# A change to a kernel

A Trainium2 kernel in raw Bass. Each change is traced through the code before it is run; then its result is given, and at the end why.

## The inputs

From the reference program:

~~~python
kernel_name = 'mk_gnn_ffn_d1_gnn_r8_6fe119'
~~~

The reference program's inputs, by name, type and shape:

~~~text
x: float32 [6250, 256]
src: int32 [200000]
dst: int32 [200000]
edge_attr_2: float32 [200000, 2]
L0_gnn_W_forward: float32 [64, 256]
L0_gnn_W_reverse: float32 [64, 256]
L0_gnn_attn_forward: float32 [1, 4, 64]
L0_ffn_gate_w: float32 [256, 16]
L0_ffn_gate_b: float32 [16]
L0_ffn_w1: float32 [16, 256, 512]
L0_ffn_b1: float32 [16, 512]
L0_ffn_w2: float32 [16, 512, 256]
L0_ffn_b2: float32 [16, 256]
L0_ffn_gamma: float32 [256]
L0_ffn_beta: float32 [256]
~~~

## The kernel

This version passes the check below. Parts that the changes do not touch are left out, as marked.

~~~python
from contextlib import ExitStack
import concourse.bass as bass
# ... lines 3 to 8 stand in the diff
ACT = mybir.ActivationFunctionType
AX = mybir.AxisListType
ds = bass.ds
P = 128
N = 6250
D = 256
HD = 64
HEADS = 4
NT = -(-N // P)
NP = NT * P
# ... lines 19 to 21 left out
TRIPLE = 3
PARTS = [0, 3] + list(range(6, NT, 6)) + [NT]
NPART = len(PARTS) - 1
assert all(p % TRIPLE == 0 for p in PARTS[:-1])
MOST = max(b - a for a, b in zip(PARTS, PARTS[1:]))
assert NG * U == NT and NG % 2 == 1
EDGES = 200000
K = 16
CHUNK = K * P
RING = 2
EARLY = 1
EARLY_SETS = 8
NCH = -(-EDGES // (CHUNK * RING)) * RING
NIT = NCH // RING
W = 16
WSH = 4
UPC = 8
# ... lines 39 to 54 stand in the diff
COLS = HD + HEADS
ROW = 2 * COLS
# ... lines 57 to 59 left out
F = 512
KC = D // P
FC = F // P
# ... lines 63 to 65 left out
NJ = (2 * N + E * (P - 1)) // P + 1
# ... lines 67 to 71 left out
SLOTS = E * CAP + P
XROW = D + 3
# ... lines 74 to 78 left out
def after(eng, sem, count):
    if isinstance(count, int) and count <= 0:
        return
    eng.wait_ge(sem, count)
# ... lines 83 to 100 left out
    step(NG - 1, 0, NG // 2)
# ... lines 102 to 108 stand in the diff
    dispatched = nc.dram_tensor("dispatched", (SLOTS, XROW), F32).ap()
    expert_rows = nc.dram_tensor("expert_rows", (2 * NP, D), F32).ap()
    with ExitStack() as whole:
        def tensors(ctx):
            def sb(name, shape, dt=F32):
                return ctx.enter_context(nc.sbuf_tensor(name, shape, dt))
            def ps(name, shape, dt=F32):
                return ctx.enter_context(nc.psum_tensor(name, shape, dt))
            def sem(name):
                return ctx.enter_context(nc.semaphore(name))
            return sb, ps, sem
        sb, _, sem = tensors(whole)
        ident = sb("ident", [P, P])
# ... lines 122 to 128 stand in the diff
        more_turns = sb("more_turns", [1, 1], I32)
        run_end = sb("run_end", [1, E], I32)
        pad_row = sb("pad_row", [P, XROW])
        sent = [sem("rows_sent0"), sem("rows_sent1")]
        shared = sb("shared", [P, max(HEADS * (NP + W), E * FC * D + R5 * KC * F + E * FC + D + E * D)])
# ... lines 134 to 142 left out
        s_x = [sem(f"x_loaded{v}") for v in range(4)]
# ... lines 144 to 148 left out
        with ExitStack() as graph:
            gsb, _, _ = tensors(graph)
            acc = shared[0:MSG, 0:HEADS * (NP + W)].rearrange("p (h n) -> p h n", h=HEADS)
            run_max = gsb("run_max", [P, K, HEADS])
            neg_shift = gsb("neg_shift", [P, 1])
# ... lines 154 to 162 left out
            constants = sem("constants3")
# ... lines 164 to 206 stand in the diff
            dst_i = dst_rel[:, :].bitcast(I32)
            attn_sb = sb("attn_sb", [HD, HEADS])
            w_all = sb("w_all", [P, KC, ROW])
            stats = sb("stats", [P, 2, MOST, 6])
# ... lines 211 to 213 left out
            x_tr = lohi[:, :, :].rearrange("p m n -> p (m n)")[:, 0:3 * 2 * D]\
# ... lines 215 to 229 stand in the diff
            lohi_c = sb("lohi_c", [P, 2, 7])
            row = [lohi[0:1, 0, :], lohi[0:1, 1, :], behind[0:1, :]]
# ... lines 232 to 235 left out
            p_xt = ps("p_xt", [P, 3, 512])
# ... lines 237 to 241 left out
            s_edge = sem("destinations_and_edge_weights_loaded")
            s_w = sem("weights_loaded")
            s_ident = sem("ident_ready")
            s_chain = sem("dve_steps")
            s_eps = sem("eps_ready")
            s_bn = sem("stats_ready")
# ... lines 248 to 253 left out
            s_tabc = [sem("table_tiles_copied_act"), sem("table_tiles_copied_dve")]
# ... lines 255 to 260 stand in the diff
            s_lohi = sem("range_steps")
            s_ten = sem("maxima_columns")
            s_tenc = sem("maxima_reduced")
            s_shift = sem("shift_value")
            s_init = sem("pool_steps")
            s_hot = sem("one_hot_sources_moved")
# ... lines 267 to 275 left out
            def copied(n):
# ... lines 277 to 306 stand in the diff
                a, b = PARTS[i], PARTS[i + 1]
                return dram[a * P:b * P, :].rearrange("(u p) d -> p u d", p=P)
# ... lines 309 to 315 stand in the diff
                                 tr.rearrange("(c p) f -> p c f", p=P)).then_inc(s_w, 16)
                sp.dma_start(attn_sb[:, :], g["attn_t"]).then_inc(s_w, 16)
                for i in range(NPART):
                    after(sp, s_x[i % 4], 16 * (i // 4))
                    load(i)
                    if i == 1:
                        sp.dma_start(hot_key[0:NF // 3, :, :].bitcast(I32),
                                     g["src_hot"].rearrange("(a b) p -> a b p", b=3)).then_inc(s_hot, 16)
# ... lines 324 to 330 stand in the diff
                    sp.dma_start(rows_of(table, i), tab[:, i % 4, 0:PARTS[i + 1] - PARTS[i], :])\
                      .then_inc(s_stored[i % 4], 16)
# ... lines 333 to 342 stand in the diff
                pool.wait_ge(s_init, 1)
                pool.affine_select(out=ident[:, :], in_=ident[:, :], compare_op=ALU.not_equal, fill=1.0,
                                   base=0, pattern=[[-1, P]], channel_multiplier=1).then_inc(s_ident, 1)
                pool.memset(ones[:, :], 1.0).then_inc(s_ident, 1)
                pool.iota(iota_w[:, :], pattern=[[1, W]], base=0, channel_multiplier=0,
# ... lines 348 to 355 stand in the diff
                pool.tensor_copy(third[:, 0, :], third[:, 0, :].bitcast(I32)).then_inc(s_init, 1)
                pool.wait_ge(s_init, 4)
                for m in range(2):
                    pool.tensor_scalar(late[m], source, float((m + 1) * GP * P), float(GP * P), ALU.is_ge, ALU.mult)\
                        .then_inc(s_init, 1)
                for m in range(2):
                    pool.tensor_scalar(third[:, m + 1, :], third[:, 0, :], float((m + 1) * GP * P), None, ALU.is_ge)\
                        .then_inc(s_init, 1)
                pool.wait_ge(s_init, 8)
                pool.tensor_tensor(source, source, late[0], ALU.subtract).then_inc(s_init, 1)
                pool.tensor_scalar(third[:, 0, :], third[:, 1, :], -1.0, 1.0, ALU.mult, ALU.add).then_inc(s_init, 1)
# ... lines 367 to 395 stand in the diff
            def _(act):
                def copy(q):
# ... lines 398 to 401 left out
                    act.activation(x_tr[:, q % 3, 0:n, :, :].rearrange("p w c n -> p (w c n)"),
                                   p_xt[:, q % 3, 0:n * D], ACT.Copy).then_inc(s_xtc, 1)
                def table_copy(j):
                    i = part_of[TRIPLE * j]
                    act.wait_ge(s_tab, j + 1)
                    act.wait_ge(s_rstd, i + 1)
# ... lines 408 to 414 stand in the diff
                        last = act.activation(tab[:, i % 4, u, :], p_tab[:, j % 3, m * ROW:(m + 1) * ROW], ACT.Copy,
                                              scale=rstd[:, i % 4, u:u + 1])
                    last.then_inc(s_tabc[0], 1)
                def deviation(i):
                    n = PARTS[i + 1] - PARTS[i]
                    act.wait_ge(s_mv, i + 1)
                    if i >= 4:
                        for copies, m in copied_part(i - 4):
                            act.wait_ge(copies, m)
                    act.activation(rstd[:, i % 4, 0:n], mv[:, i % 3, 0:n, 1], ACT.Sqrt, bias=eps[:, 0:1])\
                       .then_inc(s_sd, 1)
# ... lines 426 to 439 stand in the diff
                for q in range(pairs):
# ... lines 441 to 447 left out
                    if q >= 2 and deviated < NPART and 2 * q >= PARTS[deviated - 1]:
                        deviation(deviated)
# ... lines 450 to 457 stand in the diff
                    deviated += 1
# ... lines 459 to 469 stand in the diff
                for _ in range(16):
                    pe.transpose(p_tab[:, 2, 0:P], ident[:, :], ident[:, :])
# ... lines 472 to 476 left out
                last.then_inc(s_wp, 1)
                def transpose(q):
                    after(pe, s_xtc, q - 2)
                    for t in pair(q):
# ... lines 481 to 487 stand in the diff
                    q, j, m = t // 2, t // TRIPLE, t % TRIPLE
# ... lines 489 to 491 left out
                    if m == 0 and j >= 3:
                        copies, n = copied(j - 2)[0 if by_act(j) else 1]
# ... lines 494 to 542 left out
            def _(dve):
                done = [0]
                def link(ins):
                    done[0] += 1
                    ins.then_inc(s_chain, 1)
                    dve.wait_ge(s_chain, done[0])
# ... lines 549 to 555 stand in the diff
                                           p_a[:, 2 * d * HEADS:2 * (d + 1) * HEADS]
# ... lines 557 to 559 left out
                dve.wait_ge(s_wp, 2)
# ... lines 561 to 564 left out
                def statistics(i, first, last):
                    dve.wait_ge(s_x[i % 4], 16 * (i // 4 + 1))
# ... lines 567 to 573 stand in the diff
                    after(dve, s_sd, i - 2)
# ... lines 575 to 581 left out
                def table_copy(j):
# ... lines 583 to 585 left out
                    dve.wait_ge(s_rstd, i + 1)
# ... lines 587 to 593 stand in the diff
                       .then_inc(s_tabc[1], 1)
                def largest(i):
                    n = PARTS[i + 1] - PARTS[i]
                    for copies, m in copied_part(i):
                        dve.wait_ge(copies, m)
# ... lines 599 to 625 left out
                        largest(i - 1)
# ... lines 627 to 651 stand in the diff
                dve.tensor_reduce(lohi[:, 0, :], by_unit, AX.X, ALU.min).then_inc(s_lohi, 1)
# ... lines 653 to 659 stand in the diff
                    dve.tensor_reduce(lohi_c[0:UB, m, :], of[0:UB, :, :].rearrange("p a (b q) -> p (a b) q", q=P)
                                      [:, 0:7, :], AX.X, op).then_inc(s_lohi, 1)
                dve.wait_ge(s_mp, 2)
                dve.tensor_reduce(ten_max[:, :], p_d[0:10, 0:P], AX.X, ALU.max).then_inc(s_tenc, 1)
# ... lines 664 to 668 left out
                by_chunk = [row[m].rearrange("p (c u) -> p c u", u=UPC) for m in range(3)]
# ... lines 670 to 710 left out
        with ExitStack() as ctx:
            sb, ps, sem = tensors(ctx)
# ... lines 713 to 717 left out
            rel_x = sb("rel_x", [P, K])
# ... lines 719 to 727 stand in the diff
            iota_p = p_dve[:, 0:W]
            rev_p = p_dve[:, W:W + K * HEADS].rearrange("p (k h) -> p k h", k=K)
            group_p = p_dve[:, W + K * HEADS:W + K * HEADS + GP]
            attr_p = p_attr[:, 0:2 * K].rearrange("p (d k) -> p d k", d=2)
            ex_p = p_ex[:, 0:K * HEADS].rearrange("p (k h) -> p k h", k=K)
            turns = sem("pool_turns")
            attr_ready = sem("edge_weights_ready")
# ... lines 735 to 746 left out
            x_hot = sem("extra_hot_ready")
# ... lines 748 to 753 stand in the diff
                loaded = begin(0)
                for s in range(begun, RING):
                    step(s, s, 0, loaded)
                with eng.Fori(1, NIT - 2) as it:
                    loaded = begin(it)
                    for s in range(RING):
                        step(it * RING + s, s, it, loaded)
                for it in range(NIT - 2, NIT):
                    loaded = begin(it)
# ... lines 763 to 768 left out
            def whole(it):
                return isinstance(it, int) and it == NIT - 1
            def all_rows(eng, c, s, it):
                eng.wait_ge(gathered[s], arrived(c, it))
# ... lines 773 to 786 stand in the diff
            def load_own(eng, ap, most):
# ... lines 788 to 797 left out
                return last
# ... lines 799 to 811 stand in the diff
            def _(pool):
                def step(c, s, it, _):
                    pool.wait_ge(index_ready[s], 16 * (it + 1))
# ... lines 815 to 831 left out
                chunks(pool, lambda it: None, step, EARLY)
            @block.scalar
# ... lines 834 to 851 stand in the diff
                chunks(act, lambda it: None, step)
            @block.tensor
            def _(pe):
# ... lines 855 to 885 stand in the diff
                def begin(it):
                    return load_own(dve, extras[:, ds(it * RING, RING)], EXTRA * (MAXWIN + 2))
                def first_of(word):
                    return nc.s_assert_within(word & (EXTRA - 1), 0, NP - 1)
                def add_window(psum, node):
# ... lines 891 to 898 stand in the diff
                                      attr_p[:, 0, :].unsqueeze(2).broadcast_to([P, K, COLS]), ALU.mult)\
                       .then_inc(fwd_part, 1)
                    dve.tensor_tensor(p_part[:, :, :], rows[:, s, :, COLS:COLS + HD],
                                      attr_p[:, 1, :].unsqueeze(2).broadcast_to([P, K, HD]), ALU.mult)\
                       .then_inc(rev_part, 1)
# ... lines 904 to 909 stand in the diff
# ... lines 910 to 915 left out
                    dve.tensor_tensor(raw[:, :, :], rows[:, s, :, HD:COLS], rev_p, ALU.add).then_inc(raw_ready, 1)
# ... lines 917 to 924 stand in the diff
                    dve.tensor_tensor(run_max[:, 0:real, :], run_max[:, 0:real, :], score[:, 0:real, :], ALU.max)\
# ... lines 926 to 932 left out
                    dve.tensor_tensor(
                        hot_ex[:, :, :, :],
                        hot[:, :, :].unsqueeze(2).broadcast_to([P, K, HEADS, W]),
# ... lines 936 to 960 stand in the diff
                        after(dve, added, c * UPC + u)
                        add_window(p_win[0:MSG, u * HEADS * W:(u + 1) * HEADS * W], words[u])\
                            .then_inc(added, 1)
                def extra_windows(c, s, word):
                    with dve.If(word > EXTRA - 1):
                        ahead, = load(dve, before[:, ds(c, 1)], NCH * (MAXWIN + 1))
# ... lines 967 to 995 left out
                dve.sem_inc(hot_built, 2 * HOT)
                dve.tensor_copy(iota_p, iota_w[:, :]).then_inc(s_iota, 1)
                dve.wait_ge(s_ident, 4)
# ... lines 999 to 1006 stand in the diff
        g[n] for n in ("token_rows", "expert_f", "expert_of_tile", "row_of_tile", "more_turns", "run_end",
                       "pad_row", "dispatched"))
    ident, ones, eps, acc, run_max, neg_shift, sent, routed, padded = (
# ... lines 1010 to 1015 left out
    with ExitStack() as ctx:
        brief, ps, sem = tensors(ctx)
        sb = g["node_sb"]
# ... lines 1019 to 1024 left out
        stats = sb("stats3", [P, U, 6])
# ... lines 1026 to 1045 left out
        spare = sb("spare", [P, E * NT + (2 + E) * NJ])
# ... lines 1047 to 1070 left out
        s_chain = sem("dve_steps3")
# ... lines 1072 to 1075 left out
        s_bn = sem("stats_ready3")
# ... lines 1077 to 1470 left out
def stage_experts(nc, tensors, g):
    block = g["block"]
    token_rows, expert_of_tile, row_of_tile, more_turns, expert_f, sent = (
        g[n] for n in ("token_rows", "expert_of_tile", "row_of_tile", "more_turns", "expert_f", "sent"))
    run_end, pad_row = g["run_end"], g["pad_row"]
    ident, eps, dispatched, expert_rows, w2_sb, w2_loaded, routed, padded, returned = (
        g[n] for n in ("ident", "eps", "dispatched", "expert_rows", "w2_sb", "w2_loaded", "routed", "padded",
                       "returned"))
    with ExitStack() as ctx:
        sb, ps, sem = tensors(ctx)
# ... lines 1481 to 1494 left out
        p_x = ps("p_x4", [P, 2, 512])
# ... lines 1496 to 1532 left out
        def load(eng, of, i, first, n, most=E - 1):
# ... lines 1534 to 1590 left out
                    state["row"] = load(sp, row_of_tile, i, AHEAD, 1 if last else R5, E * CAP)
# ... lines 1592 to 1729 left out
            def finish(j, r, e):
                dve.wait_ge(s_y, j + 1)
                dve.tensor_tensor(p_y[:, r % 2, 0:D], p_y[:, r % 2, 0:D], tile_row(b2_sb, e), ALU.add)\
                   .then_inc(s_biased, 1)
                dve.wait_ge(s_biased, j + 1)
                dve.wait_ge(s_weight, 4 * j + 4)
                dve.wait_ge(s_own, j + 1)
                dve.scalar_tensor_tensor(out=ys[:, r, :], in0=p_y[:, r % 2, 0:D], scalar=weight[:, r:r + 1],
                                         in1=own[:, r % 2, :], op0=ALU.mult, op1=ALU.add).then_inc(s_ys, 1)
# ... lines 1739 to 1749 left out
    with ExitStack() as ctx:
        sb, ps, sem = tensors(ctx)
        gamma = sb("gamma", [P, D])
        LOADED, STORED, KEPT, SUMS = 3, 2, 4, 4
# ... lines 1754 to 1763 left out
        stats = sb("stats5", [P, 2, U, 6])
# ... lines 1765 to 1775 left out
        s_bn = sem("stats_ready5")
# ... lines 1777 to 1919 left out
def tile_row(rows, t, at=0, n=D):
# ... lines 1921 to 1923 left out
def kernel(**inputs):
# ... lines 1925 to 1928 left out
    pad = NCH * CHUNK - EDGES
# ... lines 1930 to 1940 stand in the diff
        "w_rev": a["L0_gnn_W_reverse"],
# ... lines 1942 to 1964 left out
~~~

## The check

Each version is built for the chip and then run in the instruction-level simulator with its race detector on. The run must end, and the outputs must be finite and agree with the reference within bounds. A version can fail by a data race, a semaphore race, a deadlock, NaN or inf, wrong values, a read of memory that it has not written, or a refusal by the build. The simulator fills memory that was never written with NaN and refuses most reads of bytes that still belong to an earlier tile.

## Change 1, to the kernel above

~~~diff
--- before.py
+++ after.py
@@ -3,6 +3,7 @@
 from concourse import mybir
 F32 = mybir.dt.float32
 BF16 = mybir.dt.bfloat16
+F32R = mybir.dt.float32r
 I32 = mybir.dt.int32
 U32 = mybir.dt.uint32
 ALU = mybir.AluOpType
@@ -39,16 +40,16 @@
 KU = K // UPC
 NU = NCH * UPC
 UB = NU // 7
-HOT = 2
+FILL = 2
+HOT = 2 * FILL
 NF = HOT * (NIT - 1)
-KG = K - 1
+KG = K - FILL
 K_LAST = -(-(EDGES - (NCH - 1) * CHUNK) // P)
 GP = -(-NT // 3)
 HALF = -(-GP // 2)
 ORDER = list(range(HALF)) + list(range(NT - 2 * GP, GP)) + list(range(HALF, NT - 2 * GP))
-LEAD = 1
 EXTRA = 8192
-assert HOT == RING and EARLY < RING and NF % 3 == 0 and HALF <= NT - 2 * GP and UPC * HEADS * W <= 512
+assert HOT == FILL * RING and FILL == 2 and EARLY < RING and NF % 3 == 0 and HALF <= NT - 2 * GP and UPC * HEADS * W <= 512
 assert K_LAST > EARLY_SETS
 MAXWIN = NP // W
 MSG = HD + 1
@@ -102,7 +103,7 @@
 def unrolled(eng, step):
     for i in range(NG):
         step(i, i % 2, i // 2)
-def build(nc, x, src, src_hot, src_hot_t, dst, attr, w_fwd, w_rev, w_fwd_t, w_rev_t, attn_t, gate_w, gate_b,
+def build(nc, x, edge, src_hot, src_hot_t, dst, attr, w_fwd, w_rev, w_fwd_t, w_rev_t, attn_t, gate_w, gate_b,
           w1, b1, w2, b2, gamma, beta, out):
     table = nc.dram_tensor("node_table", (NP, ROW), F32).ap()
     keys = nc.dram_tensor("hot_keys", (HOT + NF, P), F32).ap()
@@ -122,7 +123,6 @@
         ones = sb("ones", [P, P])
         eps = sb("eps", [P, 1])
         iota_w = sb("iota_w", [P, W])
-        token_rows = sb("token_rows", [P, NT, D])
         expert_f = sb("expert_f", [P, NJ])
         expert_of_tile = sb("expert_of_tile", [1, NJ], I32)
         row_of_tile = sb("row_of_tile", [1, NJ], I32)
@@ -164,43 +164,50 @@
             run_known = sem("run_ends_ready")
             with ExitStack() as nodes:
                 node_sb, _, _ = tensors(nodes)
+                token_rows = node_sb("token_rows", [P, NT, D])
                 xs = node_sb("xs", [P, R5, XROW])
                 stage_nodes(nc, tensors, locals())
                 stage_experts(nc, tensors, locals())
 def stage_edges(nc, tensors, g):
     block = g["block"]
-    x, src, dst, attr, table, dispatched = (g[n] for n in ("x", "src", "dst", "attr", "table", "dispatched"))
-    ident, ones, eps, iota_w, token_rows, acc, run_max, neg_shift = (
-        g[n] for n in ("ident", "ones", "eps", "iota_w", "token_rows", "acc", "run_max", "neg_shift"))
+    x, edge, dst, attr, table, dispatched = (g[n] for n in ("x", "edge", "dst", "attr", "table", "dispatched"))
+    ident, ones, eps, iota_w, acc, run_max, neg_shift = (
+        g[n] for n in ("ident", "ones", "eps", "iota_w", "acc", "run_max", "neg_shift"))
     with ExitStack() as edges:
         esb, _, esem = tensors(edges)
-        attr_all = esb("attr_all", [P, 2, NCH * K])
+        parts = esb("parts", [P, NT, 2, ROW], F32R)
+        assert 2 * ROW >= D
+        x_at = NP + W
+        assert x_at + NT * D <= HEADS * (NP + W)
+        x_rows = g["shared"][:, x_at:x_at + NT * D].rearrange("p (t d) -> p t d", t=NT)
         dst_rel = esb("dst_rel", [P, NCH * K])
         firsts = esb("firsts", [1, NU], I32)
         extras = esb("extras", [1, NCH], I32)
         before = esb("before", [1, NCH], I32)
         behind = esb("behind", [P, NU])
         third = esb("third", [P, 3, NF])
-        key = esb("key", [P, HOT, P])
+        key = esb("key", [P, RING, FILL, P])
+        onehot = esb("onehot", [P, GP, P], F32R)
         group_first = esb("group_first", [P, GP])
-        key_ready = esem("keys_loaded")
+        key_ready = [esem(f"keys_loaded{s}") for s in range(RING)]
         early_rows = esem("early_rows_gathered")
         s_x, hot_rows, keys = (g[n] for n in ("s_x", "hot_rows", "keys"))
-        over_x = token_rows[:, :, :].rearrange("p t d -> p (t d)").bitcast(BF16)
-        parts = over_x[:, 0:NT * 3 * ROW].rearrange("p (t m r) -> p t m r", t=NT, m=3)
-        onehot = over_x[:, NT * 3 * ROW:NT * 3 * ROW + GP * P].rearrange("p (g e) -> p g e", g=GP)
-        assert NT * 3 * ROW + GP * P <= 2 * NT * D and 3 * ROW * 2 <= D * 4
-        index = esb("index", [P, RING, K], I32)
+        sources = 2 * NCH * K
+        assert 9 * P + 2 * D + sources <= NP + W
+        attr_head = g["shared"][:, 9 * P + 2 * D:9 * P + 2 * D + sources].rearrange("p (d c) -> p d c", d=2)
+        zeroed = esem("first_sums_zeroed")
+        x_zeroed = esem("other_sums_zeroed")
+        index = esb("index", [P, RING, 3, K], I32)
         rows = esb("rows", [P, RING, K, ROW])
         chunk_at = 4 * MOST * ROW - EARLY * K * ROW
-        assert EARLY_SETS * ROW <= chunk_at and chunk_at + 5 * NCH <= ((RING - EARLY) * K - 1) * ROW
+        assert EARLY_SETS * ROW <= chunk_at and chunk_at + 5 * NCH <= ((RING - EARLY) * K - FILL) * ROW
         index_ready = [esem(f"index_ready{s}") for s in range(RING)]
         gathered = [esem(f"gathered{s}") for s in range(RING)]
         prepared = esem("edges_prepared")
         def gather(pool, s, ks, done):
             for k in ks:
                 pool.indirect_dma_start(out=rows[:, s, k, :], out_offset=None, in_=table,
-                                        in_offset=bass.IndirectOffsetOnAxis(ap=index[:, s, k:k + 1], axis=0))\
+                                        in_offset=bass.IndirectOffsetOnAxis(ap=index[:, s, 0, k:k + 1], axis=0))\
                     .then_inc(done, 16)
         with ExitStack() as ctx:
             sb, ps, sem = tensors(ctx)
@@ -215,15 +222,10 @@
                 .rearrange("p (v w c n) -> p v w c n", v=3, w=2, c=KC)
             tab = rows[:, :, :, :].rearrange("p s k r -> p (s k r)")[:, 0:4 * MOST * ROW]\
                 .rearrange("p (v u r) -> p v u r", v=4, u=MOST)
-            spare = attr_all[:, :, :].rearrange("p d c -> p (d c)")
+            spare = g["shared"]
             hot_key = spare[:, 0:3 * P].rearrange("p (b e) -> p b e", b=3)
             hot_late = spare[:, 3 * P:9 * P].rearrange("p (m b e) -> p m b e", m=2, b=3)
             w_nat = spare[0:HD, 9 * P:9 * P + 2 * D].rearrange("p (d n) -> p d n", d=2)
-            rest = spare[:, 9 * P:9 * P + 2 * MOST * ROW].rearrange("p (v u r) -> p v u r", v=2, u=MOST)
-            LAST_PART = PARTS[NPART] - PARTS[NPART - 1]
-            rest_end = 9 * P + 2 * MOST * ROW
-            assert rest_end + LAST_PART * ROW <= 2 * NCH * K
-            last_rest = spare[:, rest_end:rest_end + LAST_PART * ROW].rearrange("p (u r) -> p u r", u=LAST_PART)
             tab_max = sb("tab_max", [P, 2, HEADS])
             ten = sb("ten", [P, 10])
             ten_max = sb("ten_max", [10, 1])
@@ -255,6 +257,7 @@
             s_max = sem("table_max_taken")
             s_stored = [sem(f"table_stored{v}") for v in range(4)]
             s_part = sem("table_parts_act")
+            s_low = sem("table_low_parts_dve")
             s_wp = sem("weight_steps_pe")
             s_wd = sem("weight_steps_dve")
             s_mp = sem("ranges_and_maxima_moved")
@@ -277,30 +280,9 @@
                 return (s_tabc[0], n // 3), (s_tabc[1], n - n // 3)
             def copied_part(i):
                 return copied(-(-PARTS[i + 1] // TRIPLE))
-            high_at, mid_at, rest_at, low_at = {}, {}, {}, {}
-            act_steps, pool_steps = 0, 12
-            for i in range(NPART + 2):
-                if i < NPART:
-                    act_steps += 1
-                    high_at[i] = act_steps
-                if i >= 2:
-                    act_steps += 1
-                    mid_at[i - 2] = act_steps
             LATE = NPART - 3
-            for i in range(LATE + 1):
-                if i < LATE:
-                    pool_steps += 1
-                    rest_at[i] = pool_steps
-                if i >= 1:
-                    pool_steps += 1
-                    low_at[i - 1] = pool_steps
-            parts_done = pool_steps
-            late_rest_at = {LATE: 2, LATE + 2: 3, LATE + 1: 4}
-            late_low_at = {LATE: 5, LATE + 1: 6, LATE + 2: 7}
-            tab_left, late_done = 4, 7
-            def rest_of(i):
-                n = PARTS[i + 1] - PARTS[i]
-                return last_rest[:, 0:n, :] if i == NPART - 1 else rest[:, i % 2, 0:n, :]
+            low_at = {i: 13 + i for i in range(LATE)}
+            parts_done, low_late = 12 + LATE, NPART - LATE
             def part_of_parts(i, m):
                 return parts[:, PARTS[i]:PARTS[i + 1], m, :]
             def rows_of(dram, i):
@@ -309,7 +291,7 @@
             @block.sync
             def _(sp):
                 def load(i):
-                    sp.dma_start(token_rows[:, PARTS[i]:PARTS[i + 1], 0:D], rows_of(x, i)).then_inc(s_x[i % 4], 16)
+                    sp.dma_start(x_rows[:, PARTS[i]:PARTS[i + 1], :], rows_of(x, i)).then_inc(s_x[i % 4], 16)
                 for d, (nat, tr) in enumerate(((g["w_fwd"], g["w_fwd_t"]), (g["w_rev"], g["w_rev_t"]))):
                     sp.dma_start(w_nat[:, d, :], nat).then_inc(s_w, 16)
                     sp.dma_start(w_all[:, :, d * COLS:d * COLS + HD],
@@ -324,7 +306,8 @@
                         sp.dma_start(third[:, 0, :].bitcast(I32), g["src_hot_t"]).then_inc(s_hot, 16)
                 sp.dma_start(dst_i[:, :], dst).then_inc(s_edge, 16)
                 for s in range(RING):
-                    sp.dma_start(index[:, s, :], src[s]).then_inc(index_ready[s], 16)
+                    sp.dma_start(index[:, s, :, :], edge[s]).then_inc(index_ready[s], 16)
+                sp.dma_start(attr_head, attr).then_inc(s_edge, 16)
                 for i in range(NPART):
                     for copies, n in copied_part(i):
                         sp.wait_ge(copies, n)
@@ -333,10 +316,6 @@
                 sp.wait_ge(s_init, 12)
                 sp.dma_start(keys[HOT:HOT + NF, :].rearrange("(a b) p -> a b p", b=3), hot_key[0:NF // 3, :, :]).then_inc(s_hot, 16)
                 sp.wait_ge(s_hot, 48)
-                sp.wait_ge(s_init, parts_done)
-                sp.wait_ge(s_chain, late_done)
-                sp.wait_ge(s_edge, 16)
-                sp.dma_start(attr_all[:, :, :], attr).then_inc(s_edge, 16)
             @block.gpsimd
             def _(pool):
                 pool.memset(ident[:, :], 0.0).then_inc(s_init, 1)
@@ -348,8 +327,12 @@
                           allow_small_or_imprecise_dtypes=True).then_inc(s_ident, 1)
                 pool.iota(group_first[:, :], pattern=[[P, GP]], base=0, channel_multiplier=1,
                           allow_small_or_imprecise_dtypes=True).then_inc(s_ident, 1)
-                pool.memset(acc[:, 1:HEADS, :], 0.0).then_inc(s_init, 1)
+                pool.memset(g["shared"][0:MSG, x_at + NT * D:HEADS * (NP + W)], 0.0).then_inc(s_init, 1)
                 pool.wait_ge(s_hot, 32)
+                def clear_x(i):
+                    for copies, n in copied_part(i):
+                        pool.wait_ge(copies, n)
+                    pool.memset(x_rows[0:MSG, PARTS[i]:PARTS[i + 1], :], 0.0).then_inc(x_zeroed, 1)
                 source = hot_key[0:NF // 3, :, :]
                 late = [hot_late[0:NF // 3, m, :, :] for m in range(2)]
                 pool.tensor_copy(source, source.bitcast(I32)).then_inc(s_init, 1)
@@ -367,29 +350,21 @@
                 pool.wait_ge(s_init, 10)
                 pool.tensor_tensor(source, source, late[1], ALU.subtract).then_inc(s_init, 1)
                 pool.tensor_tensor(third[:, 1, :], third[:, 1, :], third[:, 2, :], ALU.subtract).then_inc(s_init, 1)
-                def low(i):
-                    pool.wait_ge(s_part, mid_at[i])
-                    pool.wait_ge(s_init, rest_at[i])
-                    pool.tensor_tensor(part_of_parts(i, 2), rest_of(i), part_of_parts(i, 1), ALU.subtract)\
-                        .then_inc(s_init, 1)
                 for i in range(LATE):
-                    n = PARTS[i + 1] - PARTS[i]
-                    pool.wait_ge(s_part, high_at[i])
-                    if i >= 2:
-                        pool.wait_ge(s_init, low_at[i - 2])
-                    pool.tensor_tensor(rest_of(i), tab[:, i % 4, 0:n, :], part_of_parts(i, 0),
-                                       ALU.subtract).then_inc(s_init, 1)
-                    if i >= 1:
-                        low(i - 1)
-                low(LATE - 1)
+                    pool.wait_ge(s_part, i + 1)
+                    pool.tensor_tensor(part_of_parts(i, 1), tab[:, i % 4, 0:PARTS[i + 1] - PARTS[i], :],
+                                       part_of_parts(i, 0).bitcast(F32), ALU.subtract).then_inc(s_init, 1)
+                    clear_x(i)
+                for i in range(LATE, NPART):
+                    clear_x(i)
                 for v in range(4):
                     pool.wait_ge(s_stored[v], 16 * ((NPART + 3 - v) // 4))
                 pool.wait_ge(s_max, 2 * NPART)
                 pool.wait_ge(s_init, parts_done)
-                pool.wait_ge(s_chain, tab_left)
-                for s in range(HOT):
+                pool.wait_ge(s_low, low_late)
+                for s in range(RING):
                     pool.wait_ge(index_ready[s], 16)
-                    gather(pool, s, [KG], early_rows)
+                    gather(pool, s, range(KG, K), early_rows)
                 for s in range(EARLY + 1):
                     gather(pool, s, range(KG if s < EARLY else EARLY_SETS), gathered[s])
             @block.scalar
@@ -408,7 +383,7 @@
                     if i >= 4:
                         act.wait_ge(s_stored[i % 4], 16 * (i // 4))
                         act.wait_ge(s_max, 2 * (i - 3))
-                        act.wait_ge(s_init, rest_at[i - 4])
+                        act.wait_ge(s_init, low_at[i - 4])
                     for t in triple(j):
                         u = t - PARTS[i]
                         m = t % TRIPLE
@@ -426,14 +401,8 @@
                 def high(i):
                     for copies, n in copied_part(i):
                         act.wait_ge(copies, n)
-                    act.activation(parts[:, PARTS[i]:PARTS[i + 1], 0, :], tab[:, i % 4, 0:PARTS[i + 1] - PARTS[i], :],
+                    act.activation(part_of_parts(i, 0), tab[:, i % 4, 0:PARTS[i + 1] - PARTS[i], :],
                                    ACT.Copy).then_inc(s_part, 1)
-                def middle(i):
-                    if i < LATE:
-                        act.wait_ge(s_init, rest_at[i])
-                    else:
-                        act.wait_ge(s_chain, late_rest_at[i])
-                    act.activation(part_of_parts(i, 1), rest_of(i), ACT.Copy).then_inc(s_part, 1)
                 act.wait_ge(s_eps, 1)
                 act.activation(ten_max[:, :], eps[0:10, :], ACT.Sqrt, bias=eps[0:10, 0:1])
                 deviated, given, kept = 0, 2, 0
@@ -450,8 +419,6 @@
                         deviated += 1
                     if kept < NPART and 2 * q >= PARTS[kept + 1] + 6:
                         high(kept)
-                        if kept >= 2:
-                            middle(kept - 2)
                         kept += 1
                 while deviated < NPART:
                     deviation(deviated)
@@ -459,11 +426,13 @@
                 while given < triples:
                     table_copy(given)
                     given += 3
-                for i in range(kept, NPART + 2):
-                    if i < NPART:
-                        high(i)
-                    if i >= 2:
-                        middle(i - 2)
+                for i in range(kept, NPART):
+                    high(i)
+                act.wait_ge(s_ten, 3)
+                act.wait_ge(s_wp, 1)
+                act.wait_ge(s_hot, 48)
+                act.activation(acc[:, 0, :], eps[0:MSG, 0:1].broadcast_to([MSG, NP + W]), ACT.Copy, scale=0.0)\
+                   .then_inc(zeroed, 1)
             @block.tensor
             def _(pe):
                 pe.wait_ge(s_ident, 1)
@@ -481,7 +450,7 @@
                         pe.wait_ge(s_x[part_of[t] % 4], 16 * (part_of[t] // 4 + 1))
                         for c in range(KC):
                             at = (t % 2) * D + c * P
-                            last = pe.transpose(p_xt[:, q % 3, at:at + P], token_rows[:, t, c * P:(c + 1) * P],
+                            last = pe.transpose(p_xt[:, q % 3, at:at + P], x_rows[:, t, c * P:(c + 1) * P],
                                                 ident[:, :])
                     last.then_inc(s_xt, 1)
                 def product(t):
@@ -549,7 +518,6 @@
                 dve.memset(eps[:, :], LN_EPS).then_inc(s_eps, 1)
                 dve.memset(run_max[:, :, :], -3.0e38)
                 dve.memset(tab_max[:, :, :], 0.0)
-                dve.memset(acc[:, 0:1, :], 0.0)
                 dve.wait_ge(s_wp, 1)
                 for d in range(2):
                     last = dve.tensor_copy(w_all[:, :, d * COLS + HD:(d + 1) * COLS],
@@ -567,7 +535,7 @@
                     if first == 0:
                         after(dve, s_mv, i - 1)
                     for u in range(first, last):
-                        dve.bn_stats(stats[:, i % 2, u, :], token_rows[:, PARTS[i] + u, :]).then_inc(s_bn, 1)
+                        dve.bn_stats(stats[:, i % 2, u, :], x_rows[:, PARTS[i] + u, :]).then_inc(s_bn, 1)
                 def aggregate(i):
                     n = PARTS[i + 1] - PARTS[i]
                     dve.wait_ge(s_bn, PARTS[i + 1])
@@ -587,7 +555,7 @@
                     if i >= 4:
                         dve.wait_ge(s_stored[i % 4], 16 * (i // 4))
                         dve.wait_ge(s_max, 2 * (i - 3))
-                        dve.wait_ge(s_init, rest_at[i - 4])
+                        dve.wait_ge(s_init, low_at[i - 4])
                     dve.tensor_tensor(tab[:, i % 4, u:u + n, :],
                                       p_tab[:, j % 3, 0:n * ROW].rearrange("p (u r) -> p u r", r=ROW),
                                       rstd[:, i % 4, u:u + n].unsqueeze(2).broadcast_to([P, n, ROW]), ALU.mult)\
@@ -627,25 +595,10 @@
                 largest(NPART - 1)
                 dve.wait_ge(s_max, 2 * NPART)
                 dve.tensor_copy(ten[:, 0:8], tab_max[:, :, :].rearrange("p d h -> p (d h)")).then_inc(s_ten, 1)
-                def late_rest(i):
-                    dve.wait_ge(s_part, high_at[i])
-                    if i < NPART - 1:
-                        dve.wait_ge(s_init, low_at[i - 2])
-                    dve.tensor_tensor(rest_of(i), tab[:, i % 4, 0:PARTS[i + 1] - PARTS[i], :], part_of_parts(i, 0),
-                                      ALU.subtract).then_inc(s_chain, 1)
-                    done[0] += 1
-                    assert done[0] == late_rest_at[i]
-                def late_low(i):
-                    dve.wait_ge(s_part, mid_at[i])
-                    dve.wait_ge(s_chain, late_rest_at[i])
-                    dve.tensor_tensor(part_of_parts(i, 2), rest_of(i), part_of_parts(i, 1), ALU.subtract)\
-                       .then_inc(s_chain, 1)
-                    done[0] += 1
-                    assert done[0] == late_low_at[i]
-                for i in (LATE, LATE + 2, LATE + 1):
-                    late_rest(i)
                 for i in range(LATE, NPART):
-                    late_low(i)
+                    dve.wait_ge(s_part, i + 1)
+                    dve.tensor_tensor(part_of_parts(i, 1), tab[:, i % 4, 0:PARTS[i + 1] - PARTS[i], :],
+                                      part_of_parts(i, 0).bitcast(F32), ALU.subtract).then_inc(s_low, 1)
                 dve.wait_ge(s_tab, triples)
                 dve.wait_ge(s_edge, 16)
                 link(dve.tensor_copy(dst_rel[:, :], dst_i[:, :]))
@@ -653,7 +606,7 @@
                 dve.tensor_reduce(lohi[:, 1, :], by_unit, AX.X, ALU.max).then_inc(s_lohi, 1)
                 dve.wait_ge(s_edge, 32)
                 for d in range(2):
-                    dve.tensor_reduce(ten[:, 8 + d:9 + d], attr_all[:, d, :], AX.X, ALU.max,
+                    dve.tensor_reduce(ten[:, 8 + d:9 + d], attr_head[:, d, :], AX.X, ALU.max,
                                       apply_absolute_value=True).then_inc(s_ten, 1)
                 dve.wait_ge(s_mp, 1)
                 for m, (of, op) in enumerate(((p_xt, ALU.min), (p_tab, ALU.max))):
@@ -719,9 +672,8 @@
             iota_x = sb("iota_x", [P, W])
             p_part = ps("p_part", [P, K, HD])
             p_win = ps("p_win", [P, 512])
-            p_extra = ps("p_extra", [P, 512])
-            p_x = p_extra[:, 0:HEADS * W]
-            p_hot = ps("p_hot", [P, 512])
+            p_hot = ps("p_hot", [P, FILL, 512])
+            p_x = p_hot[:, 0, TRIPLE * ROW:TRIPLE * ROW + HEADS * W]
             p_dve = ps("p_dve", [P, 512])
             p_attr = ps("p_attr", [P, 512])
             p_ex = ps("p_ex", [P, 512])
@@ -748,6 +700,7 @@
             x_summed = sem("extra_window_summed")
             s_iota = sem("iota_in_psum")
             hot_built = sem("one_hot_ready")
+            hot_half = sem("one_hot_first_half_used")
             hot_third = sem("one_hot_rows_first_third")
             hot_kept = sem("one_hot_rows_kept")
             def chunks(eng, begin, step, begun=0):
@@ -773,14 +726,14 @@
                 if isinstance(it, int) and it == 0:
                     eng.wait_ge(early_rows, 16 * HOT)
                 elif not whole(it):
-                    eng.wait_ge(hot_kept, 2 * (fill_of(s, it) + 1))
+                    eng.wait_ge(hot_kept, 2 * (fill_of(s, it) + FILL))
             def fill_of(s, it):
-                return (it - 1) * HOT + s
-            def coming(s, it, ahead):
+                return (it - 1) * HOT + s * FILL
+            def coming(s, it, ahead, j):
                 t, jt = (s + ahead) % RING, it + (s + ahead) // RING
                 if isinstance(jt, int) and not 0 < jt < NIT - 1:
                     return None
-                return fill_of(t, jt), t, jt
+                return fill_of(t, jt) + j, t, jt, j
             def load(eng, ap, most):
                 return nc.values_load_multi_w_load_instructions(
                     ap, engines=[eng.engine], min_val=0, max_val=most)[1]
@@ -799,13 +752,14 @@
             @block.sync
             def _(sp):
                 def step(c, s, it, _):
+                    if not whole(it):
+                        sp.wait_ge(hot_built, 2 * FILL * (c - 1))
+                        sp.dma_start(key[:, s, :, :], keys[ds(c * FILL, FILL), :].partition_broadcast(P))\
+                          .then_inc(key_ready[s], 16)
                     after(sp, gathered[s], 16 * KG * it)
-                    sp.dma_start(index[:, s, :], src[c] if isinstance(c, int)
-                                 else src[ds(c, 1)].rearrange("a p k -> (a p) k")).then_inc(index_ready[s], 16)
-                    if s == 0 and not whole(it):
-                        sp.wait_ge(hot_built, 2 * HOT * it)
-                        sp.dma_start(key[:, :, :], keys[ds(it * HOT, HOT), :].partition_broadcast(P))\
-                          .then_inc(key_ready, 16)
+                    sp.wait_ge(attr_ready, c - RING + 1)
+                    sp.dma_start(index[:, s, :, :], edge[c] if isinstance(c, int)
+                                 else edge[ds(c, 1)].rearrange("a p m k -> (a p) m k")).then_inc(index_ready[s], 16)
                 sp.wait_ge(early_rows, 16 * HOT)
                 chunks(sp, lambda it: None, step, RING)
             @block.gpsimd
@@ -834,18 +788,20 @@
             def _(act):
                 def step(c, s, it, _):
                     after(act, msg_ready, c)
-                    act.activation(attr_p, attr_all[:, :, ds(c * K, K)], ACT.Copy)\
-                       .then_inc(attr_ready, 1)
+                    act.wait_ge(index_ready[s], 16 * (it + 1))
+                    act.activation(attr_p, index[:, s, 1:3, :].bitcast(F32), ACT.Copy).then_inc(attr_ready, 1)
+                    if coming(s, it, 1, 0):
+                        keep_first(c + 1, *coming(s, it, 1, 0))
                     act.wait_ge(score_ready, c + 1)
                     after(act, val_ready, c)
                     act.activation(ex_p, score[:, :, :], ACT.Exp, bias=neg_shift[:, 0:1])\
                        .then_inc(exp_ready, 1)
-                    if coming(s, it, LEAD):
-                        keep_first(c + LEAD, *coming(s, it, LEAD))
-                def keep_first(c, f, s, it):
+                    if coming(s, it, 1, 1):
+                        keep_first(c + 1, *coming(s, it, 1, 1))
+                def keep_first(c, f, s, it, j):
                     act.wait_ge(hot_rows, f + 1)
                     after(act, msg_ready, c - RING + 1)
-                    act.activation(rows[:, s, KG, :], p_hot[:, 0:ROW], ACT.Copy, scale=third[:, 0, ds(f, 1)])\
+                    act.activation(rows[:, s, KG + j, :], p_hot[:, j, 0:ROW], ACT.Copy, scale=third[:, 0, ds(f, 1)])\
                        .then_inc(hot_third, 1)
                 act.wait_ge(prepared, 1)
                 act.wait_ge(s_init, 12)
@@ -855,31 +811,37 @@
                 def begin(it):
                     return load_own(pe, extras[:, ds(it * RING, RING)], EXTRA * (MAXWIN + 2))
                 def step(c, s, it, loaded):
-                    if coming(s, it, LEAD):
-                        fetch(*coming(s, it, LEAD))
+                    if coming(s, it, 1, 1):
+                        fetch(*coming(s, it, 1, 1))
                     pe.wait_ge(msg_ready, c + 1)
                     pe.wait_ge(val_ready, c + 1)
                     after(pe, added, UPC * c)
                     sum_units(pe, p_win[:, :], hot_ex[:, :, :, :], UPC).then_inc(summed, 1)
-                    with pe.If(loaded[s] > EXTRA - 1):
+                    extra_sums(c, loaded[s])
+                    if coming(s, it, 2, 0):
+                        fetch(*coming(s, it, 2, 0))
+                def extra_sums(c, word):
+                    with pe.If(word > EXTRA - 1):
                         ahead, = load(pe, before[:, ds(c, 1)], NCH * (MAXWIN + 1))
-                        with pe.Fori(0, loaded[s] >> 13) as j:
+                        with pe.Fori(0, word >> 13) as j:
                             pe.wait_ge(x_hot, ahead + j + 1)
                             sum_units(pe, p_x, hot_ex[:, :, :, :], 1).then_inc(x_summed, 1)
                         pe.nop()
-                def fetch(f, s, it):
-                    after(pe, hot_kept, 2 * f)
+                def fetch(f, s, it, j):
+                    after(pe, hot_kept, 2 * (f - FILL + 1))
                     for gr in ORDER:
                         if gr in (0, ORDER[HALF]):
                             pe.wait_ge(hot_built, 2 * (HOT + f) + 1 + (gr > 0))
                         width = len(range(gr, NT, GP))
-                        for m in range(3):
-                            last = pe.matmul(p_hot[:, 0:width * ROW], onehot[:, gr, :],
+                        for m in range(2):
+                            last = pe.matmul(p_hot[:, j, 0:width * ROW], onehot[:, gr, :],
                                              parts[:, gr:NT:GP, m, :], start=(gr == 0 and m == 0),
-                                             stop=(gr == ORDER[-1] and m == 2))
+                                             stop=(gr == ORDER[-1] and m == 1))
+                        if gr == HALF - 1:
+                            last.then_inc(hot_half, 1)
                     last.then_inc(hot_rows, 1)
                 pe.wait_ge(s_init, parts_done)
-                pe.wait_ge(s_chain, late_done)
+                pe.wait_ge(s_low, low_late)
                 chunks(pe, begin, step)
             @block.vector
             def _(dve):
@@ -891,8 +853,6 @@
                     to = acc[:, :, ds(node, W)]
                     return dve.tensor_tensor(to, to, psum.rearrange("p (h w) -> p h w", h=HEADS), ALU.add)
                 def step(c, s, it, loaded):
-                    if coming(s, it, LEAD):
-                        build_hot(*coming(s, it, LEAD))
                     all_rows(dve, c, s, it)
                     dve.wait_ge(attr_ready, c + 1)
                     dve.tensor_tensor(rows[:, s, :, 0:COLS], rows[:, s, :, 0:COLS],
@@ -904,6 +864,8 @@
                     dve.tensor_tensor(rev_p, rows[:, s, :, COLS + HD:ROW],
                                       attr_p[:, 1, :].unsqueeze(2).broadcast_to([P, K, HEADS]), ALU.mult)\
                        .then_inc(rev_score, 1)
+                    if coming(s, it, 1, 1):
+                        second_half(*coming(s, it, 1, 1))
                     if isinstance(c, int) and c == 0:
                         dve.wait_ge(s_iota, 1)
                     after(dve, val_ready, c)
@@ -917,8 +879,8 @@
                     dve.wait_ge(raw_ready, c + 1)
                     dve.scalar_tensor_tensor(out=score[:, :, :], in0=raw[:, :, :], scalar=0.2, in1=raw[:, :, :],
                                              op0=ALU.mult, op1=ALU.max).then_inc(score_ready, 1)
-                    if not isinstance(c, int) or c > 0:
-                        finish(c - 1, (s - 1) % RING)
+                    if coming(s, it, 1, 0):
+                        keep_others(*coming(s, it, 1, 0))
                     dve.wait_ge(score_ready, c + 1)
                     after(dve, max_taken, c)
                     real = K_LAST if final(c) else K
@@ -936,25 +898,35 @@
                         ex_p.unsqueeze(3).broadcast_to([P, K, HEADS, W]), ALU.mult)\
                        .then_inc(val_ready, 1)
                     extra_windows(c, s, loaded[s])
-                    if coming(s, it, LEAD):
-                        keep_others(*coming(s, it, LEAD))
-                def build_hot(f, s, it):
-                    dve.wait_ge(key_ready, 16 * it)
+                    if coming(s, it, 1, 1):
+                        keep_others(*coming(s, it, 1, 1))
+                    if coming(s, it, 2, 0):
+                        first_half(*coming(s, it, 2, 0))
+                        second_half(*coming(s, it, 2, 0))
+                    finish(c)
+                    if coming(s, it, 2, 1):
+                        first_half(*coming(s, it, 2, 1))
+                def first_half(f, s, it, j):
+                    dve.wait_ge(key_ready[s], 16 * it)
+                    after(dve, hot_half, f)
+                    build_hot(s, j, 0, HALF)
+                def second_half(f, s, it, j):
                     after(dve, hot_rows, f)
-                    for a, b in ((0, HALF), (HALF, GP)):
-                        dve.tensor_tensor(onehot[:, a:b, :],
-                                          key[:, s, :].unsqueeze(1).broadcast_to([P, b - a, P]),
-                                          group_p[:, a:b].unsqueeze(2).broadcast_to([P, b - a, P]), ALU.is_equal)\
-                           .then_inc(hot_built, 1)
-                def keep_others(f, s, it):
+                    build_hot(s, j, HALF, GP)
+                def build_hot(s, j, a, b):
+                    dve.tensor_tensor(onehot[:, a:b, :],
+                                      key[:, s, j, :].unsqueeze(1).broadcast_to([P, b - a, P]),
+                                      group_p[:, a:b].unsqueeze(2).broadcast_to([P, b - a, P]), ALU.is_equal)\
+                       .then_inc(hot_built, 1)
+                def keep_others(f, s, it, j):
                     dve.wait_ge(hot_third, f + 1)
-                    row = rows[:, s, KG, :]
+                    row = rows[:, s, KG + j, :]
                     for m in range(1, 3):
                         after(dve, hot_kept, 2 * f + m - 1)
-                        dve.scalar_tensor_tensor(out=row, in0=p_hot[:, m * ROW:(m + 1) * ROW],
+                        dve.scalar_tensor_tensor(out=row, in0=p_hot[:, j, m * ROW:(m + 1) * ROW],
                                                  scalar=third[:, m, ds(f, 1)], in1=row, op0=ALU.mult, op1=ALU.add)\
                            .then_inc(hot_kept, 1)
-                def finish(c, s):
+                def finish(c):
                     words = load_own(dve, firsts[:, ds(c * UPC, UPC)], NP - 1)
                     dve.wait_ge(summed, c + 1)
                     for u in range(UPC):
@@ -999,8 +971,9 @@
                 dve.tensor_copy(group_p, group_first[:, :]).then_inc(s_iota, 1)
                 dve.wait_ge(s_iota, 2)
                 dve.wait_ge(s_init, 12)
+                dve.wait_ge(zeroed, 1)
+                dve.wait_ge(x_zeroed, NPART)
                 chunks(dve, begin, step)
-                finish(NCH - 1, RING - 1)
 def stage_nodes(nc, tensors, g):
     block = g["block"]
     token_rows, expert_f, expert_of_tile, row_of_tile, more_turns, run_end, pad_row, dispatched = (
@@ -1930,11 +1903,13 @@
     src = np.pad(a["src"], (0, pad), mode="edge").reshape(NCH, K, P).transpose(0, 2, 1)
     dst = np.pad(a["dst"], (0, pad), constant_values=N).reshape(NCH, K, P).transpose(2, 0, 1)
     attr = np.pad(a["edge_attr_2"], ((0, pad), (0, 0)), mode="edge").reshape(NCH, K, P, 2).transpose(2, 3, 0, 1)
+    by_chunk = np.ascontiguousarray(attr.transpose(2, 0, 1, 3))
+    src_hot = src.reshape(NIT, RING, P, K)[1:, :, :, KG:].transpose(0, 1, 3, 2).reshape(NF, P)
     arrays = {
         "x": np.pad(a["x"], ((0, NP - N), (0, 0))),
-        "src": src,
-        "src_hot": src.reshape(NIT, RING, P, K)[1:, 0:HOT, :, K - 1].reshape(NF, P),
-        "src_hot_t": src.reshape(NIT, RING, P, K)[1:, 0:HOT, :, K - 1].reshape(NF, P).T,
+        "edge": np.concatenate([src[:, :, None, :], by_chunk.view(np.int32)], axis=2),
+        "src_hot": src_hot,
+        "src_hot_t": src_hot.T,
         "dst": dst.reshape(P, NCH * K),
         "attr": attr.reshape(P, 2, NCH * K),
         "w_fwd": a["L0_gnn_W_forward"],
~~~

### Trace

1. Hunks in order.
- F32R is added; FILL=2, HOT=4, KG=14, NF=192; LEAD is dropped.
- `build` takes `edge` in place of `src`. `token_rows` moves to the node scope.
- `stage_edges`: `parts` and `onehot` become F32R tensors. x lives in `shared` (`x_rows`), attr in `attr_head`. New `key[RING,FILL]`, `key_ready[s]`, `zeroed`, `x_zeroed`, `index[P,RING,3,K]`.
- `spare` becomes `shared`; the three-way split becomes two-way, with `s_low`, `low_at` and `low_late`.
- SP: the attr DMA moves up behind the index DMAs, and the waits on `s_init`, `s_chain` and `s_edge` before it go.
- Pool: `low` simplified, `clear_x` added, early gathers widened. ACT: `middle` removed, a zeroing of `acc[:,0]` added.
- Main loop: `p_hot` takes two banks, `p_extra` goes, `p_x` sits in `p_hot`. Keys load per chunk, attr comes through `index`, two fills per chunk, `hot_half` added, `finish(c)` at the end of the step.
- Host arrays: `edge`, `src_hot`.

2. Constants: NT=49, NP=6272, NCH=98, NIT=49, GP=17, HALF=9, ORDER = 0..8, 15, 16, 9..14. PARTS = 0,3,6,12,...,48,49, so NPART=10, MOST=6, LATE=7. NF//3=64 partitions of `hot_key`. The row-scratch asserts: chunk_at = 3264-2176 = 1088, EARLY_SETS*ROW=1088, and 1088+490=1578 <= 14*136=1904. They hold.

3. Does the `shared` overlay fit? x_at=6288, x ends at 18832 <= 25152. Below it: hot_key 0:384, hot_late 384:1152, w_nat 1152:1664, attr_head 1664:4800 <= 6288. Nothing overlaps. `acc` spans partitions 0:65. Pool clears 18832:25152 and each x part, ACT clears head 0. DVE waits `zeroed` 1, `x_zeroed` 10 and `s_init` 12 before `chunks`, so every acc byte is written.

4. Does `clear_x(i)` wipe x too early? It waits `copied_part(i)`. Table copies wait `s_tab` (product, after the transposes) and `s_rstd` (after bn_stats). Both readers are behind it.

5. Does ACT zero head 0 too early? `s_ten` 3 covers the attr reductions, `s_wp` 1 the w_nat product whose result DVE copies, `s_hot` 48 the key store, which itself followed `s_init` 12. Closed on the lines printed; the w_nat reads themselves are left out.

6. Pool counts on `s_init`: ident 1, tail memset 2, two copies 4, late pair 6, third pair 8, then 10, then 12. Low part i gives 13+i, as `low_at` says. parts_done=19, low_late=3. A table slot for part i waits `low_at[i-4]`, at most index 5, below LATE. That low needs `high(i-4)`, which ACT issues under the unchanged `kept` rule.

7. PSUM in the loop: p_part 2, p_win 1, p_hot 2, p_dve, p_attr, p_ex 3, eight banks. `p_x` is columns 408:472 of bank j=0. In PE step c, fill (c+1,0) was finished in step c-1, so a start in `p_x` clears only spent bits. ACT and DVE have read bank 0 before `x_hot`, since `keep_others` (c+1,0) stands before the extras and waits `hot_third`. The next fetch (c+2,0) waits `hot_built`, given after the DVE extras. Closed.

8. Fill counters. f for chunk c is 2(c-2)+j. Key row HOT+f = 2c+j, matching `ds(c * FILL, FILL)`. The key slot reload at c waits `hot_built` 4(c-1). The last build of chunk c-2 leaves 8+2(2(c-4)+2)=4c-4, equal. At c=2 and c=3 the starting 8 suffices. fetch f waits `hot_kept` 2(f-1), covering f-2, the previous user of the same j bank.

9. First trips: DVE step 0 builds f=0 entirely, then runs finish(0), then `first_half(1)` waits `hot_half` 1. PE step 0 sums, then fetches f=0, which gives it. In DVE step 1, `second_half(1)` waits `hot_rows` 1. PE step 1 fetches f=1. ACT step 1 keeps f=0 before the exp and f=1 after. Middle c: `second_half` of (c+1,1) needs only the fetch from step c-1. Last: it=47, s=1 gives jt=48 and None everywhere; chunk 96 and 97 use whole gathers. No cycle.

10. `index` reload at c waits `gathered[s]` 16*14*it and `attr_ready` c-1, the attr copy of chunk c-2; early columns are covered by `early_rows` 64 (2 slots x 2 gathers x 16). Host `edge` is (NCH,P,3,K), matching `edge[s]`. ACT waits `index_ready[s]` before the bitcast read.

11. F32R operands: ACT, Pool and DVE all write them as F32R; each matmul streams 408 or 272 columns into one bank. SBUF in the edge scope changes by -50176-12544+53312+8704+1024+1152+256 = +1728 bytes; the full total cannot be formed from the printed lines.

12. The moved attr DMA. SP now runs `sp.dma_start(dst_i[:, :], dst).then_inc(s_edge, 16)`, two index DMAs on other semaphores, then `sp.dma_start(attr_head, attr).then_inc(s_edge, 16)`. Is there a wait between? None is printed there; the next wait is inside the `copied_part` loop, after it. The removed block held `sp.wait_ge(s_edge, 16)` directly before the attr DMA. Its destination is free, so memory is not the issue.

13. The consumer: DVE does `dve.wait_ge(s_edge, 16)`, then `link(dve.tensor_copy(dst_rel[:, :], dst_i[:, :]))`, and only later `wait_ge(s_edge, 32)`. With both DMAs in flight the count reaches 16 through a mixture, for example 10 engines of dst and 6 of attr. "DMA: Bandwidth & Descriptors" in the Trainium skill states that two in-flight DMAs sharing a semaphore let the wait pass before the first has landed, and that one issuing queue gives no FIFO completion. Does another edge order dst before the copy? DVE waits on `s_max`, `s_part` and `s_tab`, none fed by the dst DMA. So the wait for 16 is ambiguous.

14. Do other shared DMA semaphores get prefix waits? `s_hot` is waited at 32 with two issued, the third gated by `s_init` 12; `early_rows` at its full 64. Only `s_edge` is waited at a prefix with no wait between its DMAs among the printed lines.

15. Weighing: the loop counters, overlays and banks close. The `s_edge` sharing is present on every schedule, since the DMA issue order has no gate, and is an ambiguous wait before it is a stale read of `dst_i`. The forecast is a semaphore race report at the DVE wait for 16; a data race on `dst_i` is the second reading of the same fault.

Verdict before the run: it fails with a semaphore race (chance of passing: 12 in 100).

### Result

The version passed the check. It also gave the right result on a Trainium2 chip.

## Why change 1 passed

A near version failed with a data race:

~~~text
RaceCondition: Single-core race (core 0)
READ(hot_keys) without proper synchronization with prior op WRITE(hot_keys) that updates one_hot_sources_moved to 48, but this READ only waited on one_hot_sources_moved >= 32. Both are SDMA packets (numbered per (queue, engine) ring, over the whole run, in the order their producers registered them): prior is packets on HWDGE queue of SP (qSPDynamicHW) engines 0,1,2,3,4,5,6,7,8,9,10,11,12,13,14,15 (#31 on engine 0); current is packets on HWDGE queue of SP (qSPDynamicHW) engines 0,1,2,3,4,5,6,7,8,9,10,11,12,13,14,15 (#32 on engine 0): the two DMAs spray these bytes over their engines differently [cut]
[cut]
~~~

From that version to this one:

~~~diff
--- before.py
+++ after.py
@@ -316,4 +316,5 @@
                 sp.wait_ge(s_init, 12)
                 sp.dma_start(keys[HOT:HOT + NF, :].rearrange("(a b) p -> a b p", b=3), hot_key[0:NF // 3, :, :]).then_inc(s_hot, 16)
+                sp.wait_ge(s_hot, 48)
             @block.gpsimd
             def _(pool):
~~~

The sharpest risk on a printed edge is the key table. SP stores it with `sp.dma_start(keys[HOT:HOT + NF, :]...)`, and the loop's SP block reads it back into `key`. `sp.wait_ge(s_hot, 48)` orders the two. The near version lacks only that line, and its message names READ(hot_keys) against the WRITE that takes `one_hot_sources_moved` to 48, with only 32 waited. Nothing else printed covers the first read: at c=2 SP waits `hot_built` 4, met by `dve.sem_inc(hot_built, 2 * HOT)`, which DVE runs before its `zeroed` wait. ACT's `s_hot` wait therefore does not reach that read. It does reach the read at c=3 and later, because SP's step at c=2 ends with `attr_ready` 1, which ACT gives after its own wait for `s_hot` 48. Sharing a queue does not help either, since the message says the two DMAs spray differently.

The blamed `s_edge` prefix likely holds through the table stores. DVE's copies from part 4 on run `dve.wait_ge(s_stored[i % 4], 16 * (i // 4))`. SP issues those stores after the dst and attr DMAs. By the DMA skill page, an increment lands only after every earlier write of its SDMA engine, across queues. A 128-partition store uses all 16 engines, so its full count implies both earlier DMAs landed before DVE reaches `dve.wait_ge(s_edge, 16)`.

The trace in hindsight. The forecast was wrong. Step 13 failed: it listed "`s_max`, `s_part` and `s_tab`, none fed by the dst DMA" and left out DVE's `dve.wait_ge(s_stored[i % 4], 16 * (i // 4))`, printed in the table-copy hunk. It assumed that an order needs a semaphore raised by the dst DMA itself. SP's printed order (dst, indices, attr, then the table stores), part 4 lying below NPART=10, and the page's strongly ordered increment show the wait for 16 comes after both landed. The page's warning about shared counts is true, but applies while both are still in flight. Step 15's "present on every schedule" falls with it.

Step 14 counted `s_hot` without following the third transfer to its reader. Step 8 followed the key slot's reuse, but no step asked what orders the DRAM store of `keys` before its first read; `sp.wait_ge(s_hot, 48)` does. The counts in steps 8 and 11 recompute correctly.

To carry over. When a DMA moves up beside another on one semaphore, list every wait the consumer passes first, including full-count waits on later 16-engine DMAs of the same queue, before calling a prefix wait ambiguous. For a DRAM table written and re-read by DMAs of one queue, find the completion wait between them.
